# A change to a kernel

A Trainium2 kernel in raw Bass. Each change is traced through the code before it is run; then its result is given, and at the end why.

## The inputs

From the reference program:

~~~python
kernel_name = 'mk_decoder_preln_d1_seqx_r4_4e9f67'
~~~

The reference program's inputs, by name, type and shape:

~~~text
x: float32 [32, 256, 256]
ctx_1024: float32 [32, 256, 256]
fside_Bx16xSxS2_0: float32 [32, 16, 256, 256]
fside_SxS2_0: float32 [256, 256]
mask_BxS2_bf0: bool [32, 256]
L0_attn_Wq: float32 [1024, 256]
L0_attn_Wk: float32 [128, 256]
L0_attn_Wv: float32 [128, 256]
L0_attn_Wo: float32 [256, 1024]
L0_xattn_Wq: float32 [256, 256]
L0_xattn_bq: float32 [256]
L0_xattn_Wk: float32 [256, 256]
L0_xattn_bk: float32 [256]
L0_xattn_Wv: float32 [256, 256]
L0_xattn_bv: float32 [256]
L0_xattn_Wo: float32 [256, 256]
L0_xattn_bo: float32 [256]
L0_ffn_gate_w: float32 [8, 256]
L0_ffn_lb_bias: float32 [8]
L0_ffn_w1: float32 [8, 256, 256]
L0_ffn_w2: float32 [8, 256, 256]
L0_ffn_cfc: float32 [256, 256]
L0_ffn_cproj: float32 [256, 256]
~~~

## The kernel

This version passes the check below. Parts that the changes do not touch are left out, as marked.

~~~python
from contextlib import ExitStack
import concourse.bass as bass
from concourse import mybir
F32 = mybir.dt.float32
F16 = mybir.dt.float16
U32 = mybir.dt.uint32
U8 = mybir.dt.uint8
ALU = mybir.AluOpType
ACT = mybir.ActivationFunctionType
AX = mybir.AxisListType
P = 128
BATCHES, T, D = 32, 256, 256
CT = T // P
CD = D // P
AH, AD = 8, 128
BH, BD = 16, 16
NE = 8
# ... lines 18 to 23 stand in the diff
W_UP = 64.0
R_UP = 4.0
H_UP = R_UP * R_UP
MASKED = -3.0e38
# ... lines 28 to 37 stand in the diff
XO0 = WO0 + AH * D
W10 = XO0 + CD * D
W20 = W10 + NX * CD * HID
# ... lines 41 to 43 left out
NC = IO0 + NE
STAGE = 1024
# ... lines 46 to 48 left out
ORDERS = {name: order(text) for name, text in dict(
# ... lines 50 to 62 left out
    scalar="""
        c_sq:8@4 a_n:1@1 a_s:2@1 a_q:3@1 a_pt:1@1 a_n:2@1 b_o:0@3 a_s:3@1 a_pv:0@1 a_s:4@1 a_n:3@1 a_pt:2@1
        a_s:5@1 a_pv:1@1 a_n:4@1 a_s:6@1 c_ln:0@3 a_pt:3@1 a_n:5@1 c_T:0@3 b_s:0@2 a_pv:2@1 w_split:7@1 b_p:0@2
        a_pt:4@1 c_gate:0@3 b_v:0@2 c_f1:0@3 b_s:1@2 c_sq:0@3 b_p:1@2 c_f1:1@3 a_n:6@1 b_s:2@2 c_sq:1@3 b_p:2@2
# ... lines 67 to 89 stand in the diff
        b_pv:11@4 b_pv:12@4 b_kv:0@3 a_s:1@2 c_f2:7@5 b_pv:13@4 a_s:2@2 a_pt:0@2 a_q:3@2 a_s:3@2 b_pv:14@4
        b_pv:15@4 a_pt:1@2 a_pv:0@2 a_s:4@2 b_o:0@4 c_f2:8@5 a_s:5@2 b_wo:0@4 a_pt:2@2 a_s:6@2 a_pv:1@2 b_kv:1@3
        a_pt:3@2 b_s:0@3 c_T:0@4 b_s:1@3 a_pv:2@2 a_pt:4@2 c_gate:0@4 c_f1:0@4 a_s:7@2 b_s:2@3 c_f1:1@4 a_pv:3@2
# ... lines 93 to 97 left out
def after(batch, per_batch, n):
    if isinstance(batch, int):
# ... lines 100 to 106 stand in the diff
            return ctx.enter_context(nc.sbuf_tensor(name, shape, dt))
        def bank(name):
            return ctx.enter_context(nc.psum_tensor(name, [P, 512], F32))
        def sem(name):
            return ctx.enter_context(nc.semaphore(name))
        wh = sb("w_hi", [P, NW], F16)
        wl = sb("w_lo", [P, NW], F16)
        cst = sb("constants", [P, NC])
        ident = cst[:, ID0:ID0 + P]
        tri = cst[:, TRI0:TRI0 + 256]
# ... lines 117 to 119 left out
        half_mask = sb("half_mask", [P, CT * T])
        pad = sb("key_padding", [P, T // 4], U32)
        b_mask = sb("b_mask", [P, CT * T])
        bq = sb("bq", [P, CD])
        bq_half = sb("bq_half", [P, CD])
# ... lines 125 to 135 left out
        acc = sb("acc", [P, CT, D])
        ln = {}
        for st in "abc":
# ... lines 139 to 148 left out
        a_q = sb("a_qT", [P, 2, 2, T])
        a_qh = sb("a_qT_hi", [P, AH, T], F16)
        a_ql = sb("a_qT_lo", [P, AH, T], F16)
        a_t = sb("a_neg_scores", [P, 2, 384])
        a_p = sb("a_probs", [P, DEPTH, 384])
        a_pTh = sb("a_probsT_hi", [P, 2, 384], F16)
        a_pTl = sb("a_probsT_lo", [P, 2, 384], F16)
# ... lines 156 to 158 left out
        a_oh = sb("a_oT_hi", [P, AH, T], F16)
        a_ol = sb("a_oT_lo", [P, AH, T], F16)
# ... lines 161 to 166 left out
        b_q2 = sb("b_qT_hi_lo", [P, 2, CD, T], F16)
        q_stack = sb("q_stack", [P, PAIRS, T], F16)
# ... lines 169 to 183 stand in the diff
        c_r = sb("c_relu", [P, 2, 2 * T])
        c_h = sb("c_hidden", [P, 2 * T])
        c_hh = sb("c_hidden_hi", [P, 2, 2 * T], F16)
# ... lines 187 to 196 left out
        g_we = sb("g_weights", [P, CT, NE])
        ps_as, ps_apt, ps_am = bank("ps_a_scores"), bank("ps_a_probsT"), bank("ps_a_misc")
# ... lines 199 to 205 stand in the diff
        s_xln, s_xres, s_ctx = sem("x_ln_loaded"), sem("x_res_loaded"), sem("ctx_loaded")
        s_out = sem("out_stored")
# ... lines 208 to 216 left out
        s_xl = {st: sem(f"{st}_xT_lo_ready") for st in "abc"}
        a_kv_ps, a_kv_ok, a_vl_ok = sem("a_kv_in_psum"), sem("a_kv_ready"), sem("a_v_lo_ready")
        a_kh_ok, a_kl_ok = sem("a_k_hi_ready"), sem("a_k_lo_ready")
        a_q_ps, a_q_ok = sem("a_q_in_psum"), sem("a_q_ready")
        a_qh_ok, a_ql_ok = sem("a_q_hi_ready"), sem("a_q_lo_ready")
        a_s_ps, a_t_ok, a_e_ok = sem("a_scores_in_psum"), sem("a_neg_scores_ready"), sem("a_exp_ready")
        a_i_ok, a_n_ok = sem("a_inv_ready"), sem("a_probs_ready")
        a_pt_ps, a_pth_ok, a_pt_ok = sem("a_probsT_in_psum"), sem("a_probsT_hi_ready"), sem("a_probsT_ready")
        a_pv_ps, a_oh_ok, a_o_ok = sem("a_pv_in_psum"), sem("a_oT_hi_ready"), sem("a_oT_ready")
# ... lines 226 to 230 left out
        b_vh_ok, b_vl_ok = sem("b_v_hi_ready"), sem("b_v_lo_ready")
        b_k_dram, b_q_dram = sem("b_k_hi_lo_stored"), sem("b_q_hi_lo_stored")
# ... lines 233 to 239 stand in the diff
        b_oh_ok, b_o_ok = sem("b_oT_hi_ready"), sem("b_oT_ready")
        b_res_ok, b_wo_ps, x2_ok = sem("x1_bo_ready"), sem("b_wo_in_psum"), sem("x2_ready")
        c_g_ps, c_gd, c_ex = sem("c_logits_in_psum"), sem("c_gate_steps"), sem("c_gate_exp")
        c_f1_ps, c_r_ok, c_sq_ok = sem("c_hidden_in_psum"), sem("c_relu_ready"), sem("c_square_ready")
        c_hh_ok, c_h_ok = sem("c_hidden_hi_ready"), sem("c_hidden_ready")
# ... lines 245 to 253 stand in the diff
            return 16 * (n // SLOTS + 1)
# ... lines 255 to 261 left out
        def iterations(eng, engine, steps):
            for i in range(BATCHES + LAGS):
                walk(engine, steps, i)
# ... lines 265 to 283 stand in the diff
                    sp.wait_ge(s_lo, n - SLOTS + 1)
                    if n < N_PIECES:
                        a, z = pieces[n]
                        sp.dma_start(bias[:, slot, 0:z - a], wpair_d[:, a:z]).then_inc(s_stage[slot], 16)
                    else:
                        sp.dma_start(bias[:, slot, :], bias_d[n - N_PIECES]).then_inc(s_bias[slot], 16)
            def a_ln(b, _):
# ... lines 291 to 355 left out
            sp.wait_ge(s_out, 16 * BATCHES)
        @block.gpsimd
        def _(gp):
            gp.memset(minus_half[:, :], -0.5).then_inc(s_fix, 1)
            gp.memset(eps[:, :], EPS).then_inc(s_fix, 1)
# ... lines 361 to 370 stand in the diff
                    gp.wait_ge(s_var[st], after(b, 2, 2))
                    gp.tensor_tensor(L["ve"][:, :], L["mv"][:, :, 1], eps[:, :], ALU.add).then_inc(s_ve[st], 1)
                    gp.tensor_tensor(L["nmean"][:, :], zeros[:, 0:CT], L["mv"][:, :, 0],
                                     ALU.subtract).then_inc(s_ve[st], 1)
                    gp.wait_ge(s_ve[st], after(b, 2, 2))
                    gp.wait_ge(s_xn[st], after(b, 2, 0))
# ... lines 377 to 382 stand in the diff
                gp.wait_ge(a_s_ps, after(b, AH, 0))
                gp.tensor_tensor(a_kl[:, :], a_k[:, :], a_kh[:, :], ALU.subtract).then_inc(a_kl_ok, 1)
            def a_q_lo(b, r):
                gp.wait_ge(a_qh_ok, after(b, 4, r + 1))
                gp.wait_ge(a_s_ps, after(b, AH, 2 * r + 2 - AH))
# ... lines 388 to 402 left out
            def b_split_q(b, _):
# ... lines 404 to 406 left out
                gp.tensor_tensor(b_q2[:, 1, :, :], b_qf[:, :, :], b_q2[:, 0, :, :], ALU.subtract).then_inc(b_ql_ok, 1)
# ... lines 408 to 414 stand in the diff
                if j == 0:
                    gp.wait_ge(b_m_ok, after(b, 1, 1))
                if j % 2 == 0:
                    gp.wait_ge(s_bias[slot], after(b, 32, 16 * (p // SLOTS + 1)))
                part = bias[:, slot, (j % 2) * 512:(j % 2) * 512 + 512]
# ... lines 420 to 441 left out
        def _(act):
            def w_hi(n):
                a, z = pieces[n]
                act.wait_ge(s_stage[n % SLOTS], stage_count(n))
                act.activation(wh[:, a:z], bias[:, n % SLOTS, 0:z - a], ACT.Copy, scale=W_UP).then_inc(s_hi, 1)
# ... lines 447 to 456 stand in the diff
                    act.wait_ge(s_nmr[st], after(b, 1, 1))
                    act.wait_ge(s_lnT[st], after(b, 1, 0))
                    for c in range(CT):
                        act.activation(L["xn"][:, c, :], x[:, c, :], ACT.Identity, bias=L["nmr"][:, c:c + 1],
                                       scale=L["rstd"][:, c:c + 1]).then_inc(s_xn[st], 1)
                return step
            def ln_hi(st, free_sem, per_batch):
                def step(b, _):
                    L = ln[st]
                    act.wait_ge(s_lnT[st], after(b, 1, 1))
                    act.wait_ge(free_sem, after(b, per_batch, 0))
                    act.activation(L["hi"][:, :, :], ln_bank[st][:, :].rearrange("p (k t) -> p k t", k=CD),
# ... lines 469 to 474 stand in the diff
                act.wait_ge(a_pv_ps, after(b, AH, 0))
                act.activation(a_vh[:, :, :], ps_am[:, T:2 * T].rearrange("p (c d) -> p c d", c=CT), ACT.Copy,
                               scale=1.0 / W_UP).then_inc(a_kv_ok, 1)
                act.wait_ge(a_kv_ok, after(b, 2, 1))
                act.wait_ge(a_s_ps, after(b, AH, 0))
# ... lines 480 to 484 left out
            def a_s(b, h):
# ... lines 486 to 490 left out
                act.activation(a_p[:, d, 128:384], a_t[:, u, 128:384], ACT.Exp, bias=a_mx[:, u, 1:2], scale=-1.0,
                               accum_out=a_sum[:, d, 1:2]).then_inc(a_e_ok, 1)
            def a_n(b, h):
                u = h % DEPTH
                act.wait_ge(a_i_ok, after(b, AH, h + 1))
                act.activation(a_p[:, u, 0:128], a_p[:, u, 0:128], ACT.Copy, scale=a_inv[:, u, 0:1])
                act.activation(a_p[:, u, 128:384], a_p[:, u, 128:384], ACT.Copy,
                               scale=a_inv[:, u, 1:2]).then_inc(a_n_ok, 1)
# ... lines 499 to 509 stand in the diff
                for m in range(CD):
# ... lines 511 to 516 stand in the diff
                    act.activation(b_q2[:, 0, m, :], ps_c1[:, m * T:(m + 1) * T], ACT.Identity, bias=bq_half[:, m:m + 1],
                                   scale=B_HALF / W_UP).then_inc(b_qh_ok, 1)
# ... lines 519 to 541 stand in the diff
                act.wait_ge(b_wo_ps, after(b, 1, 0))
                act.activation(b_oh[:, :, :], ps_bm[:, :].rearrange("p (m t) -> p m t", m=CD),
                               ACT.Copy).then_inc(b_oh_ok, 1)
            def c_gate(b, _):
                act.wait_ge(c_gd, after(b, GATE_STEPS, 1))
                act.wait_ge(c_gd, after(b, GATE_STEPS, 0))
                act.activation(g_ex[:, :, :], g_lg[:, :, :], ACT.Exp, scale=-1.0).then_inc(c_ex, 1)
            def c_f1(b, e):
# ... lines 550 to 556 stand in the diff
                act.activation(c_hh[:, e % 2, :], c_r[:, e % 2, :], ACT.Square).then_inc(c_hh_ok, 1)
            iterations(act, "scalar", dict(w_split=w_split,
                                           a_T=ln_hi("a", a_q_ps, 4), b_T=ln_hi("b", b_q_ps, 1), c_T=ln_hi("c", c_f1_ps, NX),
                                 a_ln=ln_xn("a", x_ln), b_ln=ln_xn("b", x1), c_ln=ln_xn("c", x2),
                                 a_kv=a_kv, a_q=a_q_hi, a_s=a_s, a_n=a_n, a_pt=a_pt, a_pv=a_pv, b_kv=b_kv, b_q=b_q,
                                 b_v=b_v_hi, b_s=b_s, b_p=b_p_hi, b_o=b_o_hi, c_gate=c_gate, c_f1=c_f1, c_sq=c_sq))
        @block.vector
        def _(dve):
            def w_lo(n):
                dve.wait_ge(s_hi, n + 1)
                a, z = pieces[n]
                dve.scalar_tensor_tensor(out=wl[:, a:z], in0=bias[:, n % SLOTS, 0:z - a], scalar=W_UP,
                                         in1=wh[:, a:z], op0=ALU.mult, op1=ALU.subtract).then_inc(s_lo, 1)
# ... lines 570 to 580 stand in the diff
                    if part == 0:
# ... lines 582 to 591 left out
            def ln_lo(st):
                def step(b, _):
                    L = ln[st]
# ... lines 595 to 604 left out
            def a_kv(b, _):
                dve.wait_ge(a_kv_ok, after(b, 2, 2))
                dve.wait_ge(a_pv_ps, after(b, AH, 0))
                dve.scalar_tensor_tensor(out=a_vl[:, :, :], in0=ps_am[:, T:2 * T].rearrange("p (c d) -> p c d", c=CT),
                                         scalar=1.0 / W_UP, in1=a_vh[:, :, :], op0=ALU.mult,
                                         op1=ALU.subtract).then_inc(a_vl_ok, 1)
# ... lines 611 to 627 stand in the diff
                u = h % 2
# ... lines 629 to 637 stand in the diff
                u = h % DEPTH
                dve.wait_ge(a_e_ok, after(b, AH, h + 1))
                dve.reciprocal(a_inv[:, u, :], a_sum[:, u, :]).then_inc(a_i_ok, 1)
# ... lines 641 to 647 left out
            def b_k_copy(b, _):
                dve.wait_ge(b_kh_ok, after(b, 2, 2))
                dve.wait_ge(b_kl_ok, after(b, 1, 0))
                for m in range(CD):
                    dve.tensor_scalar(b_kf[:, m, :], ps_c1[:, m * T:(m + 1) * T], 1.0 / W_UP, bk[:, m:m + 1],
                                      ALU.mult, ALU.add).then_inc(b_kf_ok, 1)
            def b_q_copy(b, _):
                dve.wait_ge(b_qh_ok, after(b, 2, 2))
                dve.wait_ge(b_ql_ok, after(b, 1, 0))
                for m in range(CD):
# ... lines 658 to 663 stand in the diff
                    last = dve.scalar_tensor_tensor(out=b_mask[:, c * T:(c + 1) * T], in0=pad[:, :].bitcast(U8),
# ... lines 665 to 667 left out
            def b_s(b, j):
                u = j % 2
                slot = (j // 2) % SLOTS
                dve.wait_ge(b_s_ps, after(b, BH, j + 1))
                dve.wait_ge(b_c_ok, after(b, BH, j + 1))
                dve.wait_ge(b_e_ok, after(b, BH, j - 1))
# ... lines 674 to 698 stand in the diff
                dve.wait_ge(b_wo_ps, after(b, 1, 0))
                dve.tensor_tensor(b_ol[:, :, :], ps_bm[:, :].rearrange("p (m t) -> p m t", m=CD),
                                  b_oh[:, :, :], ALU.subtract).then_inc(b_o_ok, 1)
            def b_wo(b, _):
# ... lines 703 to 708 left out
            def c_gate(b, part):
# ... lines 710 to 761 left out
                else:
# ... lines 763 to 766 left out
                    last.then_inc(c_gd, 1)
            def c_f2(b, e):
# ... lines 769 to 775 stand in the diff
                dve.wait_ge(c_a_ok, after(b, NX, e))
# ... lines 777 to 783 stand in the diff
            iterations(dve, "vector", dict(w_split=w_split,
# ... lines 785 to 797 stand in the diff
            def pair_product(out, stat, mov, full=False, chunks=CD):
                parts = [("h", "h"), ("h", "l"), ("l", "h")] + ([("l", "l")] if full else [])
                for k in range(chunks):
                    for n, (s, m) in enumerate(parts):
                        last = pe.matmul(out, stat(s, k), mov(m, k), start=(k == 0 and n == 0),
                                         stop=(k == chunks - 1 and n == len(parts) - 1))
                return last
            def w(part, at, width):
                return (wh if part == "h" else wl)[:, at:at + width]
            def tokens(st):
                L = ln[st]
# ... lines 809 to 811 left out
            def ln_T(st):
                def step(b, _):
                    L = ln[st]
# ... lines 815 to 822 left out
                    for k in range(CD):
                        for c in range(CT):
                            last = pe.transpose(ln_bank[st][:, k * T + c * P:k * T + (c + 1) * P],
                                                L["xn"][:, c, k * P:(k + 1) * P], ident)
                    last.then_inc(s_lnT[st], 1)
# ... lines 828 to 833 stand in the diff
                    last = pair_product(ps_am[:, T + c * AD:T + (c + 1) * AD], lambda s, k: ta(s, k, c * P, P),
# ... lines 835 to 875 stand in the diff
                pe.wait_ge(a_o_ok, after(b, AH, AH))
# ... lines 877 to 903 left out
            def b_s(b, j):
# ... lines 905 to 932 stand in the diff
                last.then_inc(b_oT_ps, 1)
            def b_wo(b, _):
# ... lines 935 to 949 left out
            def c_f1(b, e):
                weights(b, W10 + (e + 1) * CD * HID)
# ... lines 952 to 971 stand in the diff
                last.then_inc(c_f2_ps, 1)
            iterations(pe, "tensor", dict(a_T=ln_T("a"), b_T=ln_T("b"), c_T=ln_T("c"),
                                a_kv=a_kv, a_q=a_qp, a_s=a_s, a_pt=a_pt, a_pv=a_pv, a_wo=a_wo, b_kv=b_kv, b_q=b_q,
                                b_s=b_s, b_pv=b_pv, b_o=b_o_T, b_wo=b_wo, c_gate=c_gate, c_f1=c_f1,
                                c_f2=c_f2))
def constants():
    import numpy as np
    cst = np.zeros((P, NC), np.float32)
# ... lines 980 to 991 left out
def kernel(**inputs):
# ... lines 993 to 996 left out
    def chunks(m):
# ... lines 998 to 1004 stand in the diff
    wpair += [chunks(a["L0_ffn_cproj"].T)] + [chunks(a["L0_ffn_w2"][e].T) for e in range(NE)]
    wpair += [chunks(a["L0_ffn_gate_w"].T)]
    cst = constants()
# ... lines 1008 to 1034 left out
~~~

## The check

Each version is built for the chip and then run in the instruction-level simulator with its race detector on. The run must end, and the outputs must be finite and agree with the reference within bounds. A version can fail by a data race, a semaphore race, a deadlock, NaN or inf, wrong values, a read of memory that it has not written, or a refusal by the build. The simulator fills memory that was never written with NaN and refuses most reads of bytes that still belong to an earlier tile.

## Change 1, to the kernel above

~~~diff
--- before.py
+++ after.py
@@ -18,6 +18,8 @@
 NX = NE + 1
 HID = 256
 PAIRS = BH // 2
+VW = 2 * BD + 1
+GROUPS = [(0, 6), (6, 11), (11, 16)]
 DEPTH = 4
 RING = 4
 SLOTS = 4
@@ -28,10 +30,10 @@
 EPS = 1e-5
 A_SCALE = 1.0 / float(AD) ** 0.5
 B_HALF = 0.5 / float(BD) ** 0.5
-WQ0 = 0
-WK0 = WQ0 + CD * AH * AD
+WK0 = 0
 WV0 = WK0 + CD * AD
-XQ0 = WV0 + CD * AD
+WQ0 = WV0 + CD * AD
+XQ0 = WQ0 + CD * AH * AD
 XK0 = XQ0 + CD * D
 XV0 = XK0 + CD * D
 WO0 = XV0 + CD * D
@@ -67,23 +69,22 @@
         c_f1:2@3 a_pv:3@1 a_pt:5@1 b_s:3@2 c_sq:2@3 b_p:3@2 c_f1:3@3 a_s:7@1 b_s:4@2 a_pv:4@1 b_p:4@2
         w_split:8@1 c_f1:4@3 c_sq:3@3 b_s:5@2 b_p:5@2 c_f1:5@3 a_pt:6@1 b_s:6@2 a_pv:5@1 b_p:6@2 a_n:7@1
         c_sq:4@3 b_s:7@2 c_f1:6@3 w_split:9@1 b_p:7@2 a_pv:6@1 a_pt:7@1 b_s:8@2 b_p:8@2 a_pv:7@1 w_split:10@1
-        a_ln:0@0 c_sq:5@3 b_s:9@2 b_p:9@2 c_f1:7@3 b_s:10@2 w_split:11@1 b_p:10@2 c_sq:6@3 b_s:11@2 w_split:12@1
-        b_p:11@2 a_T:0@0 w_split:13@1 c_f1:8@3 w_split:14@1 b_s:12@2 w_split:15@1 b_p:12@2 w_split:3@0 a_kv:0@0
+        w_split:0@0 w_split:1@0 a_ln:0@0 w_split:2@0 c_sq:5@3 b_s:9@2 b_p:9@2 c_f1:7@3 b_s:10@2 w_split:11@1 b_p:10@2 c_sq:6@3 b_s:11@2 w_split:12@1
+        b_p:11@2 a_T:0@0 w_split:3@0 w_split:13@1 c_f1:8@3 w_split:14@1 b_s:12@2 w_split:15@1 b_p:12@2 a_kv:0@0
         b_ln:0@1 b_s:13@2 b_p:13@2 w_split:4@0 b_T:0@1 a_q:0@0 w_split:5@0 c_sq:7@3 b_s:14@2 w_split:6@0
         b_p:14@2 b_q:0@1 a_q:1@0 b_s:15@2 b_p:15@2 a_s:0@0 b_kv:0@1 a_n:0@0 a_s:1@0 a_q:2@0 a_pt:0@0""",
     vector="""
-        w_split:3@2 b_k:0@3 c_f2:7@5 a_s:2@2 a_r:1@2 a_pt:0@2 a_q:3@2 a_s:3@2 b_n:0@4 a_r:2@2 w_split:4@2
+        w_split:3@2 b_k:0@3 c_f2:7@5 a_s:2@2 a_r:1@2 a_pt:0@2 a_q:3@2 a_s:3@2 b_n:2@4 a_r:2@2 w_split:4@2
         a_s:4@2 a_pt:1@2 b_o:0@4 c_f2:8@5 a_r:3@2 a_s:5@2 a_pv:0@2 w_split:5@2 b_wo:0@4 c_ln:0@4 a_r:4@2
         c_ln:1@4 a_s:6@2 a_pt:2@2 a_ln:0@1 b_kv:0@3 a_r:5@2 a_pv:1@2 b_s:0@3 a_pt:3@2 a_r:6@2 c_T:0@4 b_s:1@3
         c_gate:0@4 c_gate:1@4 w_split:6@2 a_pv:2@2 c_gate:2@4 b_p:0@3 c_gate:3@4 c_gate:4@4 a_pt:4@2 c_gate:5@4
         b_s:2@3 c_gate:6@4 c_gate:7@4 b_p:1@3 c_gate:8@4 c_gate:9@4 c_gate:10@4 c_gate:11@4 c_gate:12@4 b_s:3@3
-        b_p:2@3 c_f2:0@4 b_s:4@3 a_s:7@2 a_pv:3@2 a_ln:1@1 b_p:3@3 c_f2:1@4 b_s:5@3 a_pt:5@2 b_p:4@3 a_r:7@2
+        b_p:2@3 c_f2:0@4 b_s:4@3 a_s:7@2 a_pv:3@2 a_ln:1@1 w_split:0@1 w_split:1@1 b_p:3@3 c_f2:1@4 b_s:5@3 a_pt:5@2 b_p:4@3 a_r:7@2
         c_f2:2@4 b_s:6@3 a_pv:4@2 w_split:7@2 b_p:5@3 b_s:7@3 a_pt:6@2 a_pv:5@2 b_p:6@3 b_s:8@3 w_split:8@2
-        c_f2:3@4 b_s:9@3 b_p:7@3 a_pv:6@2 a_pt:7@2 b_s:10@3 w_split:9@2 a_pv:7@2 w_split:10@2 b_p:8@3
-        w_split:11@2 b_p:9@3 c_f2:4@4 w_split:12@2 b_s:11@3 b_p:10@3 a_wo:0@2 b_s:12@3 b_ln:0@2 b_p:11@3 a_T:0@1
+        c_f2:3@4 b_s:9@3 b_p:7@3 a_pv:6@2 a_pt:7@2 b_s:10@3 b_n:0@3 w_split:9@2 a_pv:7@2 w_split:10@2 b_p:8@3
+        w_split:11@2 b_p:9@3 c_f2:4@4 w_split:12@2 b_s:11@3 b_p:10@3 a_wo:0@2 b_s:12@3 b_ln:0@2 b_p:11@3 a_T:0@1 w_split:2@1 w_split:3@1
         b_ln:1@2 b_s:13@3 c_f2:5@4 b_p:12@3 w_split:13@2 a_kv:0@1 b_s:14@3 b_mask:0@2 a_q:0@1 b_p:13@3 b_T:0@2
-        c_f2:6@4 a_q:1@1 b_s:15@3 w_split:14@2 b_p:14@3 b_q:0@2 a_s:0@1 a_q:2@1 w_split:15@2 b_p:15@3 a_r:0@1
-        b_r:0@3 a_s:1@1""",
+        c_f2:6@4 a_q:1@1 b_s:15@3 b_n:1@3 w_split:14@2 b_p:14@3 b_q:0@2 a_s:0@1 a_q:2@1 w_split:15@2 b_p:15@3 a_r:0@1 a_s:1@1""",
     tensor="""
         a_pv:7@3 c_f2:4@5 b_s:11@4 a_wo:0@3 b_s:12@4 c_f1:8@5 a_T:0@2 b_pv:7@4 b_s:13@4 c_f2:5@5 a_kv:0@2
         b_s:14@4 b_pv:8@4 c_f2:6@5 a_q:0@2 b_T:0@3 b_pv:9@4 b_pv:10@4 b_s:15@4 a_q:1@2 b_q:0@3 a_s:0@2 a_q:2@2
@@ -100,7 +101,6 @@
         return max(batch * per_batch + n, 0)
     return batch * per_batch + n
 N_PIECES = (NW + STAGE - 1) // STAGE
-A_PIECES = -(-XQ0 // STAGE)
 def build(nc, x_d, ctx_d, bias_d, mask_d, pad_d, wpair_d, cst_d, bq_d, bk_d, bv_d, bo_d, lb_d, stk_d, out_d):
     with ExitStack() as ctx:
         def sb(name, shape, dt=F32):
@@ -169,15 +169,14 @@
         k_even = sb("k_stack_even", [P, PAIRS, T], F16)
         k_odd = sb("k_stack_odd", [P, PAIRS, T], F16)
         b_vf = sb("b_v", [P, CT, D])
-        b_vh = sb("b_v_hi", [P, CT, D], F16)
-        b_vl = sb("b_v_lo", [P, CT, D], F16)
+        b_v3 = sb("b_v_lo_hi_one", [P, CT, BH, VW + 1], F16)
         bias = sb("bias", [P, SLOTS, 2 * CT * T])
         b_t = sb("b_neg_scores", [P, 2, CT, T])
         b_p2 = sb("b_probs_hi_lo", [P, DEPTH, CT, 2, T], F16)
         b_pT = sb("b_probsT_hi_lo", [P, RING, CT, 2, CT, P], F16)
         b_mx = sb("b_neg_max", [P, 2, CT])
-        b_sum = sb("b_sum", [P, CT, BH])
         b_inv = sb("b_inv", [P, CT, BH])
+        b_a = sb("b_out_sum", [P, CT, 6, BD])
         b_o = sb("b_out", [P, CT, D])
         b_oh = sb("b_oT_hi", [P, CD, T], F16)
         b_ol = sb("b_oT_lo", [P, CD, T], F16)
@@ -199,7 +198,7 @@
         ps_bs, ps_bp, ps_bm = bank("ps_b_scores"), bank("ps_b_probs"), bank("ps_b_misc")
         ps_c1, ps_c2 = bank("ps_c_hidden"), bank("ps_c_out")
         ln_bank = {"a": ps_am, "b": ps_c1, "c": ps_c1}
-        s_cst = sem("consts_loaded")
+        s_tab, s_cst = sem("tables_loaded"), sem("consts_loaded")
         s_stage = [sem(f"stage_loaded{n}") for n in range(SLOTS)]
         s_hi, s_lo, s_fix = sem("w_hi_ready"), sem("w_lo_ready"), sem("pool_setup_ready")
         s_bias = [sem(f"bias_loaded{n}") for n in range(SLOTS)]
@@ -233,7 +232,7 @@
         b_kst_ok, b_qst_ok = sem("b_k_stack_loaded"), sem("b_q_stack_loaded")
         b_c_ok = sem("b_bias_mask_ready")
         b_s_ps, b_t_ok, b_e_ok = sem("b_scores_in_psum"), sem("b_neg_scores_ready"), sem("b_exp_ready")
-        b_i_ok = sem("b_inv_ready")
+        b_i_ok, b_ab_ok = sem("b_inv_ready"), sem("b_out_sum_ready")
         b_ph_ok, b_p_ok = sem("b_probs_hi_ready"), sem("b_probs_hi_lo_ready")
         b_pT_ok = [sem(f"b_probsT_loaded{n}") for n in range(RING)]
         b_pv_ps, b_of_ok, b_oT_ps = sem("b_pv_in_psum"), sem("b_out_ready"), sem("b_oT_in_psum")
@@ -245,9 +244,30 @@
         c_f2_ps, c_a_ok = sem("c_out_in_psum"), sem("c_acc_ready")
         s_carry = sem("carrier")
         GATE_STEPS = 18
+        def first(b):
+            return isinstance(b, int) and b == 0
+        def final(b):
+            return isinstance(b, int) and b == BATCHES - 1
+        def a_q_bank(b, r):
+            return ps_c1 if first(b) and r % 2 == 0 else ps_am
+        def a_s_bank(b, h):
+            return ps_bs if first(b) and h % 2 else ps_as
+        def a_pt_bank(b, h):
+            return ps_bp if first(b) and h % 2 else ps_apt
+        def a_pv_bank(b, h):
+            return (ps_c2 if h % 2 else ps_bm) if first(b) else ps_am
+        def b_s_bank(b, j):
+            return ps_as if final(b) and j % 2 else ps_bs
+        def b_p_bank(b, j):
+            return ps_apt if final(b) and j % 2 else ps_bp
+        def c_f1_bank(b, e):
+            return ps_am if final(b) and e % 2 else ps_c1
+        def c_f2_bank(b, e):
+            return ps_bs if final(b) and e % 2 == 0 else ps_c2
         pieces = [(n * STAGE, min(NW, (n + 1) * STAGE)) for n in range(N_PIECES)]
-        N_CONST = 7
-        FIX = 7
+        N_CONST = 6
+        CLEARED = 6
+        FIX = CLEARED + 2
         def carry_waits(eng):
             eng.sem_inc(s_carry, 1)
         def stage_count(n):
@@ -265,19 +285,19 @@
         block = ctx.enter_context(nc.Block())
         @block.sync
         def _(sp):
-            sp.dma_start(cst[:, :], cst_d).then_inc(s_cst, 16)
             sp.dma_start(x_ln[:, :, :], x_d[0]).then_inc(s_xln, 16)
+            sp.dma_start(cst[:, :], cst_d).then_inc(s_tab, 16)
+            for n in range(SLOTS):
+                a, z = pieces[n]
+                sp.dma_start(bias[:, n, 0:z - a], wpair_d[:, a:z]).then_inc(s_stage[n], 16)
+            sp.dma_start(half_mask[:, :], mask_d).then_inc(s_cst, 16)
             sp.dma_start(bq[:, :], bq_d).then_inc(s_cst, 16)
             sp.dma_start(bk[:, :], bk_d).then_inc(s_cst, 16)
             sp.dma_start(bv[:, :], bv_d).then_inc(s_cst, 16)
             sp.dma_start(bo[:, :], bo_d).then_inc(s_cst, 16)
             sp.dma_start(lb[:, :], lb_d).then_inc(s_cst, 16)
-            sp.dma_start(half_mask[:, :], mask_d).then_inc(s_cst, 16)
             sp.dma_start(ctx_f[:, :, :], ctx_d[0]).then_inc(s_ctx, 16)
             sp.dma_start(pad[:, :], pad_d[0]).then_inc(s_pad, 16)
-            for n in range(SLOTS):
-                a, z = pieces[n]
-                sp.dma_start(bias[:, n, 0:z - a], wpair_d[:, a:z]).then_inc(s_stage[n], 16)
             def w_load(b, n):
                 if isinstance(b, int) and b == 0:
                     slot = n % SLOTS
@@ -361,10 +381,12 @@
             gp.memset(zeros[:, :], 0.0).then_inc(s_fix, 1)
             gp.memset(k_even[:, :, :], 0.0).then_inc(s_fix, 1)
             gp.memset(k_odd[:, :, :], 0.0).then_inc(s_fix, 1)
-            gp.wait_ge(s_cst, 16 * N_CONST)
-            gp.tensor_scalar(half_mask[:, :], half_mask[:, :], 0.5, None, ALU.mult).then_inc(s_fix, 1)
-            gp.tensor_scalar(bq_half[:, :], bq[:, :], B_HALF, None, ALU.mult).then_inc(s_fix, 1)
-            gp.wait_ge(s_fix, FIX)
+            gp.memset(b_v3[:, :, :, 2 * BD:VW], 1.0).then_inc(s_fix, 1)
+            gp.wait_ge(s_fix, CLEARED)
+            def halves():
+                gp.wait_ge(s_cst, 16 * N_CONST)
+                gp.tensor_scalar(half_mask[:, :], half_mask[:, :], 0.5, None, ALU.mult).then_inc(s_fix, 1)
+                gp.tensor_scalar(bq_half[:, :], bq[:, :], B_HALF, None, ALU.mult).then_inc(s_fix, 1)
             def ln_rstd(st):
                 def step(b, _):
                     L = ln[st]
@@ -377,6 +399,8 @@
                     gp.tensor_tensor(L["rstd"][:, :], L["ve"][:, :], minus_half[:, :], ALU.pow).then_inc(s_rstd[st], 1)
                     gp.wait_ge(s_rstd[st], after(b, 1, 1))
                     gp.tensor_tensor(L["nmr"][:, :], L["nmean"][:, :], L["rstd"][:, :], ALU.mult).then_inc(s_nmr[st], 1)
+                    if st == "a" and isinstance(b, int) and b == 0:
+                        halves()
                 return step
             def a_kv(b, _):
                 gp.wait_ge(a_kh_ok, after(b, 1, 1))
@@ -408,7 +432,10 @@
             def b_v_lo(b, _):
                 gp.wait_ge(b_vh_ok, after(b, 1, 1))
                 gp.wait_ge(b_pv_ps, after(b, BH, 0))
-                gp.tensor_tensor(b_vl[:, :, :], b_vf[:, :, :], b_vh[:, :, :], ALU.subtract).then_inc(b_vl_ok, 1)
+                for c in range(CT):
+                    last = gp.tensor_tensor(b_v3[:, c, :, 0:BD], b_vf[:, c, :].rearrange("p (h d) -> p h d", d=BD),
+                                            b_v3[:, c, :, BD:2 * BD], ALU.subtract)
+                last.then_inc(b_vl_ok, 1)
             def b_comb(b, j):
                 p = j // 2
                 slot = p % SLOTS
@@ -447,10 +474,6 @@
             def w_split(b, n):
                 if isinstance(b, int) and b == 0:
                     w_hi(n)
-            for n in range(A_PIECES):
-                w_hi(n)
-            act.wait_ge(s_cst, 16 * N_CONST)
-            act.wait_ge(s_fix, FIX)
             def ln_xn(st, x):
                 def step(b, _):
                     L = ln[st]
@@ -469,6 +492,8 @@
                                    ACT.Copy).then_inc(s_xh[st], 1)
                 return step
             def a_kv(b, _):
+                if isinstance(b, int) and b == 0:
+                    act.wait_ge(s_tab, 16)
                 act.wait_ge(a_kv_ps, after(b, 1, 1))
                 act.wait_ge(a_kl_ok, after(b, 1, 0))
                 act.activation(a_k[:, :], ps_am[:, 0:T], ACT.Identity, bias=pe_first, scale=1.0 / W_UP).then_inc(a_kv_ok, 1)
@@ -499,11 +524,11 @@
             def a_pt(b, h):
                 act.wait_ge(a_pt_ps, after(b, AH, h + 1))
                 act.wait_ge(a_pv_ps, after(b, AH, h - 1))
-                act.activation(a_pTh[:, h % 2, :], ps_apt[:, 0:384], ACT.Copy).then_inc(a_pth_ok, 1)
+                act.activation(a_pTh[:, h % 2, :], a_pt_bank(b, h)[:, 0:384], ACT.Copy).then_inc(a_pth_ok, 1)
             def a_pv(b, h):
                 act.wait_ge(a_pv_ps, after(b, AH, h + 1))
                 act.wait_ge(a_wo_ps, after(b, 1, 0))
-                act.activation(a_oh[:, h, :], ps_am[:, 0:T], ACT.Copy).then_inc(a_oh_ok, 1)
+                act.activation(a_oh[:, h, :], a_pv_bank(b, h)[:, 0:T], ACT.Copy).then_inc(a_oh_ok, 1)
             def b_kv(b, _):
                 act.wait_ge(b_k_ps, after(b, 1, 1))
                 act.wait_ge(b_k_dram, after(b, 64, 0))
@@ -511,6 +536,9 @@
                     act.activation(b_k2[:, 0, m, :], ps_c1[:, m * T:(m + 1) * T], ACT.Identity, bias=bk[:, m:m + 1],
                                    scale=1.0 / W_UP).then_inc(b_kh_ok, 1)
             def b_q(b, _):
+                if isinstance(b, int) and b == 0:
+                    act.wait_ge(s_cst, 16 * N_CONST)
+                    act.wait_ge(s_fix, FIX)
                 act.wait_ge(b_q_ps, after(b, 1, 1))
                 act.wait_ge(b_q_dram, after(b, 64, 0))
                 for m in range(CD):
@@ -519,23 +547,25 @@
             def b_v_hi(b, _):
                 act.wait_ge(b_vf_ok, after(b, 1, 1))
                 act.wait_ge(b_pv_ps, after(b, BH, 0))
-                act.activation(b_vh[:, :, :], b_vf[:, :, :], ACT.Copy).then_inc(b_vh_ok, 1)
+                for c in range(CT):
+                    last = act.activation(b_v3[:, c, :, BD:2 * BD], b_vf[:, c, :].rearrange("p (h d) -> p h d", d=BD),
+                                          ACT.Copy)
+                last.then_inc(b_vh_ok, 1)
             def b_s(b, j):
                 u = j % 2
                 act.wait_ge(b_t_ok, after(b, BH, j + 1))
-                act.wait_ge(b_p_ok, after(b, BH, j))
-                if j == 0:
-                    act.wait_ge(b_i_ok, after(b, 1, 0))
-                act.activation(ps_bp[:, 0:T], b_t[:, u, 0, :], ACT.Exp, bias=b_mx[:, u, 0:1], scale=-1.0,
-                               accum_out=b_sum[:, 0, j:j + 1])
-                act.activation(ps_bp[:, T:2 * T], b_t[:, u, 1, :], ACT.Exp, bias=b_mx[:, u, 1:2], scale=-1.0,
-                               accum_out=b_sum[:, 1, j:j + 1]).then_inc(b_e_ok, 1)
+                if final(b) and j == 1:
+                    act.wait_ge(a_pt_ok, BATCHES * AH)
+                act.wait_ge(b_p_ok, after(b, BH, max(j - 1, 0) if final(b) else j))
+                bank_p = b_p_bank(b, j)
+                act.activation(bank_p[:, 0:T], b_t[:, u, 0, :], ACT.Exp, bias=b_mx[:, u, 0:1], scale=-1.0)
+                act.activation(bank_p[:, T:2 * T], b_t[:, u, 1, :], ACT.Exp, bias=b_mx[:, u, 1:2], scale=-1.0).then_inc(b_e_ok, 1)
             def b_p_hi(b, j):
                 act.wait_ge(b_e_ok, after(b, BH, j + 1))
                 free = b * BH + j - DEPTH
                 if free >= 0:
                     act.wait_ge(b_pT_ok[free % RING], 16 * (free // RING + 1))
-                act.activation(b_p2[:, j % DEPTH, :, 0, :], ps_bp[:, :].rearrange("p (c t) -> p c t", c=CT),
+                act.activation(b_p2[:, j % DEPTH, :, 0, :], b_p_bank(b, j)[:, :].rearrange("p (c t) -> p c t", c=CT),
                                ACT.Copy).then_inc(b_ph_ok, 1)
             def b_o_hi(b, _):
                 act.wait_ge(b_oT_ps, after(b, 1, 1))
@@ -550,7 +580,7 @@
                 act.wait_ge(c_f1_ps, after(b, NX, e + 1))
                 act.wait_ge(c_sq_ok, after(b, NX, e - 1))
                 act.wait_ge(c_hh_ok, after(b, NX, e - 1))
-                act.activation(c_r[:, e % 2, :], ps_c1[:, :], ACT.Relu, scale=R_UP / W_UP).then_inc(c_r_ok, 1)
+                act.activation(c_r[:, e % 2, :], c_f1_bank(b, e)[:, :], ACT.Relu, scale=R_UP / W_UP).then_inc(c_r_ok, 1)
             def c_sq(b, e):
                 act.wait_ge(c_r_ok, after(b, NX, e + 1))
                 act.wait_ge(c_f2_ps, after(b, NX, e - 1))
@@ -570,11 +600,6 @@
             def w_split(b, n):
                 if isinstance(b, int) and b == 0:
                     w_lo(n)
-            for n in range(A_PIECES):
-                w_lo(n)
-            dve.wait_ge(s_lo, A_PIECES)
-            dve.wait_ge(s_cst, 16 * N_CONST)
-            dve.wait_ge(s_fix, FIX)
             def ln_parts(st, x, x_ok, x_count):
                 def step(b, part):
                     L = ln[st]
@@ -611,17 +636,19 @@
             def a_pt(b, h):
                 dve.wait_ge(a_pth_ok, after(b, AH, h + 1))
                 dve.wait_ge(a_pv_ps, after(b, AH, h - 1))
-                dve.tensor_tensor(a_pTl[:, h % 2, :], ps_apt[:, 0:384], a_pTh[:, h % 2, :],
+                dve.tensor_tensor(a_pTl[:, h % 2, :], a_pt_bank(b, h)[:, 0:384], a_pTh[:, h % 2, :],
                                   ALU.subtract).then_inc(a_pt_ok, 1)
             def a_pv(b, h):
                 dve.wait_ge(a_oh_ok, after(b, AH, h + 1))
                 dve.wait_ge(a_wo_ps, after(b, 1, 0))
-                dve.tensor_tensor(a_ol[:, h, :], ps_am[:, 0:T], a_oh[:, h, :], ALU.subtract).then_inc(a_o_ok, 1)
+                dve.tensor_tensor(a_ol[:, h, :], a_pv_bank(b, h)[:, 0:T], a_oh[:, h, :], ALU.subtract).then_inc(a_o_ok, 1)
             def a_qp(b, r):
+                if isinstance(b, int) and b == 0 and r == 0:
+                    dve.wait_ge(s_tab, 16)
                 dve.wait_ge(a_q_ps, after(b, 4, r + 1))
                 dve.wait_ge(a_ql_ok, after(b, 4, r - 1))
                 for n in range(2):
-                    last = dve.scalar_tensor_tensor(out=a_q[:, r % 2, n, :], in0=ps_am[:, n * T:(n + 1) * T],
+                    last = dve.scalar_tensor_tensor(out=a_q[:, r % 2, n, :], in0=a_q_bank(b, r)[:, n * T:(n + 1) * T],
                                                     scalar=1.0 / W_UP, in1=pe_t, op0=ALU.mult, op1=ALU.add)
                 last.then_inc(a_q_ok, 1)
             def a_s(b, h):
@@ -629,9 +656,9 @@
                 dve.wait_ge(a_s_ps, after(b, AH, h + 1))
                 dve.wait_ge(a_e_ok, after(b, AH, h - 1))
                 carry_waits(dve)
-                dve.tensor_tensor_reduce(out=a_t[:, u, 0:128], in0=ps_as[:, 0:128], in1=tri[:, 128:256], scale=-A_SCALE,
+                dve.tensor_tensor_reduce(out=a_t[:, u, 0:128], in0=a_s_bank(b, h)[:, 0:128], in1=tri[:, 128:256], scale=-A_SCALE,
                                          scalar=3.0e38, op0=ALU.add, op1=ALU.min, accum_out=a_mx[:, u, 0:1])
-                dve.tensor_tensor_reduce(out=a_t[:, u, 128:384], in0=ps_as[:, 128:384], in1=tri, scale=-A_SCALE,
+                dve.tensor_tensor_reduce(out=a_t[:, u, 128:384], in0=a_s_bank(b, h)[:, 128:384], in1=tri, scale=-A_SCALE,
                                          scalar=3.0e38, op0=ALU.add, op1=ALU.min,
                                          accum_out=a_mx[:, u, 1:2]).then_inc(a_t_ok, 1)
             def a_r(b, h):
@@ -658,6 +685,9 @@
                     dve.tensor_scalar(b_qf[:, m, :], ps_c1[:, m * T:(m + 1) * T], B_HALF / W_UP, bq_half[:, m:m + 1],
                                       ALU.mult, ALU.add).then_inc(b_qf_ok, 1)
             def b_mask_row(b, _):
+                if isinstance(b, int) and b == 0:
+                    dve.wait_ge(s_cst, 16 * N_CONST)
+                    dve.wait_ge(s_fix, FIX)
                 dve.wait_ge(s_pad, after(b, 16, 16))
                 dve.wait_ge(b_c_ok, after(b, BH, 0))
                 for c in range(CT):
@@ -674,25 +704,30 @@
                 carry_waits(dve)
                 for c in range(CT):
                     at = (j % 2) * 512 + c * T
-                    last = dve.tensor_tensor_reduce(out=b_t[:, u, c, :], in0=ps_bs[:, c * T:(c + 1) * T],
+                    last = dve.tensor_tensor_reduce(out=b_t[:, u, c, :], in0=b_s_bank(b, j)[:, c * T:(c + 1) * T],
                                                     in1=bias[:, slot, at:at + T], scale=-2.0, scalar=3.0e38,
                                                     op0=ALU.add, op1=ALU.min, accum_out=b_mx[:, u, c:c + 1])
                 last.then_inc(b_t_ok, 1)
             def b_p_lo(b, j):
                 dve.wait_ge(b_ph_ok, after(b, BH, j + 1))
-                dve.tensor_tensor(b_p2[:, j % DEPTH, :, 1, :], ps_bp[:, :].rearrange("p (c t) -> p c t", c=CT),
+                dve.tensor_tensor(b_p2[:, j % DEPTH, :, 1, :], b_p_bank(b, j)[:, :].rearrange("p (c t) -> p c t", c=CT),
                                   b_p2[:, j % DEPTH, :, 0, :], ALU.subtract).then_inc(b_p_ok, 1)
-            def b_r(b, _):
-                dve.wait_ge(b_e_ok, after(b, BH, BH))
-                dve.wait_ge(b_of_ok, after(b, 1, 0))
-                dve.reciprocal(b_inv[:, :, :], b_sum[:, :, :]).then_inc(b_i_ok, 1)
-            def b_n(b, _):
-                dve.wait_ge(b_pv_ps, after(b, BH, BH))
-                dve.wait_ge(b_i_ok, after(b, 1, 1))
+            def b_n(b, g):
+                at, to = GROUPS[g]
+                part = ps_bm[:, :].rearrange("p (c t) -> p c t", c=CT)[:, :, 0:(to - at) * VW].rearrange(
+                    "p c (h w) -> p c h w", w=VW)
+                b_o4 = b_o[:, :, at * BD:to * BD].rearrange("p c (h d) -> p c h d", d=BD)
+                dve.wait_ge(b_pv_ps, after(b, BH, to))
                 dve.wait_ge(b_oT_ps, after(b, 1, 0))
-                dve.tensor_tensor(b_o[:, :, :].rearrange("p c (h d) -> p (c h) d", d=BD),
-                                  ps_bm[:, :].rearrange("p (g d) -> p g d", d=BD),
-                                  b_inv[:, :, :].rearrange("p c h -> p (c h)").unsqueeze(2).to_broadcast([P, CT * BH, BD]),
+                carry_waits(dve)
+                dve.reciprocal(b_inv[:, :, at:to], part[:, :, :, 2 * BD]).then_inc(b_i_ok, 1)
+                dve.tensor_copy(b_a[:, :, 0:to - at, :], part[:, :, :, 0:BD]).then_inc(b_i_ok, 1)
+                dve.wait_ge(b_i_ok, after(b, 6, 2 * g + 2))
+                dve.tensor_tensor(b_a[:, :, 0:to - at, :], part[:, :, :, BD:2 * BD], b_a[:, :, 0:to - at, :],
+                                  ALU.add).then_inc(b_ab_ok, 1)
+                dve.wait_ge(b_ab_ok, after(b, 3, g + 1))
+                dve.tensor_tensor(b_o4, b_a[:, :, 0:to - at, :],
+                                  b_inv[:, :, at:to].unsqueeze(3).to_broadcast([P, CT, to - at, BD]),
                                   ALU.mult).then_inc(b_of_ok, 1)
             def b_o_lo(b, _):
                 dve.wait_ge(b_oh_ok, after(b, 1, 1))
@@ -769,7 +804,7 @@
                 dve.wait_ge(c_f2_ps, after(b, NX, e + 1))
                 if e == 0:
                     dve.wait_ge(s_out, after(b, 16, 0))
-                    dve.scalar_tensor_tensor(out=acc[:, :, :], in0=ps_c2[:, :].rearrange("p (c d) -> p c d", c=CT),
+                    dve.scalar_tensor_tensor(out=acc[:, :, :], in0=c_f2_bank(b, e)[:, :].rearrange("p (c d) -> p c d", c=CT),
                                              scalar=1.0 / (W_UP * H_UP), in1=x2[:, :, :], op0=ALU.mult,
                                              op1=ALU.add).then_inc(c_a_ok, 1)
                     return
@@ -777,7 +812,7 @@
                 if e == 1:
                     dve.wait_ge(c_gd, after(b, GATE_STEPS, GATE_STEPS))
                 for c in range(CT):
-                    last = dve.scalar_tensor_tensor(out=acc[:, c, :], in0=ps_c2[:, c * D:(c + 1) * D],
+                    last = dve.scalar_tensor_tensor(out=acc[:, c, :], in0=c_f2_bank(b, e)[:, c * D:(c + 1) * D],
                                                     scalar=g_we[:, c, e - 1:e], in1=acc[:, c, :],
                                                     op0=ALU.mult, op1=ALU.add)
                 last.then_inc(c_a_ok, 1)
@@ -785,13 +820,11 @@
                                            a_ln=ln_parts("a", x_ln, s_xln, 16), b_ln=ln_parts("b", x1, x1_ok, 1),
                                  c_ln=ln_parts("c", x2, x2_ok, 1), a_T=ln_lo("a"), b_T=ln_lo("b"), c_T=ln_lo("c"),
                                  a_wo=a_wo, a_kv=a_kv, a_pt=a_pt, a_pv=a_pv, a_q=a_qp, a_s=a_s, b_kv=b_kv, b_k=b_k_copy, b_q=b_q_copy, b_mask=b_mask_row,
-                                 b_s=b_s, b_p=b_p_lo, b_n=b_n, a_r=a_r, b_r=b_r, b_o=b_o_lo, b_wo=b_wo,
+                                 b_s=b_s, b_p=b_p_lo, b_n=b_n, a_r=a_r, b_o=b_o_lo, b_wo=b_wo,
                                  c_gate=c_gate, c_f2=c_f2))
         @block.tensor
         def _(pe):
-            pe.wait_ge(s_lo, A_PIECES)
-            pe.wait_ge(s_cst, 16 * N_CONST)
-            pe.wait_ge(s_fix, FIX)
+            pe.wait_ge(s_tab, 16)
             def weights(b, end):
                 if isinstance(b, int) and b == 0:
                     pe.wait_ge(s_lo, (end + STAGE - 1) // STAGE)
@@ -828,6 +861,7 @@
                 return step
             ta, tb, tc = tokens("a"), tokens("b"), tokens("c")
             def a_kv(b, _):
+                weights(b, WQ0)
                 pe.wait_ge(s_xl["a"], after(b, 1, 1))
                 pair_product(ps_am[:, 0:T], lambda s, k: w(s, WK0 + k * AD, AD), lambda m, k: ta(m, k))
                 for c in range(CT):
@@ -835,41 +869,54 @@
                                         lambda m, k: w(m, WV0 + k * AD, AD))
                 last.then_inc(a_kv_ps, 1)
             def a_qp(b, r):
-                if r == 0:
+                weights(b, WQ0 + (AH + 2 * r + 2) * AD)
+                if first(b):
+                    if r == 0:
+                        pe.wait_ge(s_xl["a"], 1)
+                    elif r == 1:
+                        pe.wait_ge(a_vl_ok, 1)
+                    else:
+                        pe.wait_ge(a_q_ok, r - 1)
+                elif r == 0:
                     pe.wait_ge(a_vl_ok, after(b, 1, 1))
                 else:
                     pe.wait_ge(a_q_ok, after(b, 4, r))
                 for n in range(2):
                     h = 2 * r + n
-                    last = pair_product(ps_am[:, n * T:(n + 1) * T],
+                    last = pair_product(a_q_bank(b, r)[:, n * T:(n + 1) * T],
                                         lambda s, k: w(s, WQ0 + k * AH * AD + h * AD, AD), lambda m, k: ta(m, k))
                 last.then_inc(a_q_ps, 1)
             def a_s(b, h):
                 if h == 0:
                     pe.wait_ge(a_kl_ok, after(b, 1, 1))
                 pe.wait_ge(a_ql_ok, after(b, 4, h // 2 + 1))
-                pe.wait_ge(a_t_ok, after(b, AH, h))
-                for out, q0, keys in [(ps_as[:, 0:128], 0, P), (ps_as[:, 128:384], P, T)]:
+                pe.wait_ge(a_t_ok, max(h - 1, 0) if first(b) else after(b, AH, h))
+                bank_s = a_s_bank(b, h)
+                for out, q0, keys in [(bank_s[:, 0:128], 0, P), (bank_s[:, 128:384], P, T)]:
                     for n, (q, k) in enumerate([(a_qh, a_kh), (a_qh, a_kl), (a_ql, a_kh)]):
                         last = pe.matmul(out, q[:, h, q0:q0 + P], k[:, 0:keys], start=(n == 0), stop=(n == 2))
                 last.then_inc(a_s_ps, 1)
             def a_pt(b, h):
                 u = h % DEPTH
                 pe.wait_ge(a_n_ok, after(b, AH, h + 1))
-                pe.wait_ge(a_pt_ok, after(b, AH, h))
-                pe.transpose(ps_apt[:, 0:128], a_p[:, u, 0:128], ident)
-                pe.transpose(ps_apt[:, 128:256], a_p[:, u, 128:256], ident)
-                pe.transpose(ps_apt[:, 256:384], a_p[:, u, 256:384], ident).then_inc(a_pt_ps, 1)
+                pe.wait_ge(a_pt_ok, max(h - 1, 0) if first(b) else after(b, AH, h))
+                bank_t = a_pt_bank(b, h)
+                pe.transpose(bank_t[:, 0:128], a_p[:, u, 0:128], ident)
+                pe.transpose(bank_t[:, 128:256], a_p[:, u, 128:256], ident)
+                pe.transpose(bank_t[:, 256:384], a_p[:, u, 256:384], ident).then_inc(a_pt_ps, 1)
             def a_pv(b, h):
                 u = h % 2
                 pe.wait_ge(a_pt_ok, after(b, AH, h + 1))
-                if h == 0:
+                bank_v = a_pv_bank(b, h)
+                if first(b):
+                    pe.wait_ge(a_o_ok, max(h - 1, 0))
+                elif h == 0:
                     pe.wait_ge(a_q_ok, after(b, 4, 4))
                 else:
                     pe.wait_ge(a_o_ok, after(b, AH, h))
                 for n, (v, pT) in enumerate([(a_vh, a_pTh), (a_vh, a_pTl), (a_vl, a_pTh)]):
-                    pe.matmul(ps_am[:, 0:T], v[:, 0, :], pT[:, u, 0:T], start=(n == 0), stop=False)
-                    last = pe.matmul(ps_am[:, P:T], v[:, 1, :], pT[:, u, T:384], start=False, stop=(n == 2))
+                    pe.matmul(bank_v[:, 0:T], v[:, 0, :], pT[:, u, 0:T], start=(n == 0), stop=False)
+                    last = pe.matmul(bank_v[:, P:T], v[:, 1, :], pT[:, u, T:384], start=False, stop=(n == 2))
                 last.then_inc(a_pv_ps, 1)
             def a_wo(b, _):
                 weights(b, XO0)
@@ -905,28 +952,32 @@
                 if j == 0:
                     pe.wait_ge(b_qst_ok, after(b, 16, 16))
                     pe.wait_ge(b_kst_ok, after(b, 32, 32))
-                pe.wait_ge(b_t_ok, after(b, BH, j))
+                if final(b) and j == 1:
+                    pe.wait_ge(a_t_ok, BATCHES * AH)
+                pe.wait_ge(b_t_ok, after(b, BH, max(j - 1, 0) if final(b) else j))
+                bank_s = b_s_bank(b, j)
                 k = k_even if j % 2 == 0 else k_odd
                 for c in range(CT):
-                    last = pe.matmul(ps_bs[:, c * T:(c + 1) * T], q_stack[:, j // 2, c * P:(c + 1) * P], k[:, j // 2, :],
+                    last = pe.matmul(bank_s[:, c * T:(c + 1) * T], q_stack[:, j // 2, c * P:(c + 1) * P], k[:, j // 2, :],
                                      start=True, stop=True)
                 last.then_inc(b_s_ps, 1)
             def b_pv(b, j):
                 u = (b * BH + j) % RING
                 pe.wait_ge(b_pT_ok[u], 16 * ((b * BH + j) // RING + 1))
+                g = [n for n, (at, to) in enumerate(GROUPS) if at <= j < to][0]
                 if j == 0:
                     pe.wait_ge(x2_ok, after(b, 1, 0))
                     pe.wait_ge(b_vl_ok, after(b, 1, 1))
-                for c in range(CT):
-                    at = c * D + j * BD
-                    for s in range(CT):
-                        for n, (part, v) in enumerate([(0, b_vh), (0, b_vl), (1, b_vh)]):
-                            last = pe.matmul(ps_bm[:, at:at + BD], b_pT[:, u, c, part, s, :],
-                                             v[:, s, j * BD:(j + 1) * BD], start=(s == 0 and n == 0),
-                                             stop=(s == CT - 1 and n == 2))
+                elif j == GROUPS[g][0]:
+                    pe.wait_ge(b_of_ok, after(b, 3, g))
+                for c in range(CT):
+                    at = c * T + (j - GROUPS[g][0]) * VW
+                    for n, (part, v0, s) in enumerate([(0, 0, 0), (1, BD, 0), (1, BD, 1), (0, 0, 1)]):
+                        last = pe.matmul(ps_bm[:, at + v0:at + VW], b_pT[:, u, c, part, s, :], b_v3[:, s, j, v0:VW],
+                                         start=(n == 0), stop=(n == 3))
                 last.then_inc(b_pv_ps, 1)
             def b_o_T(b, _):
-                pe.wait_ge(b_of_ok, after(b, 1, 1))
+                pe.wait_ge(b_of_ok, after(b, 3, 3))
                 for m in range(CD):
                     for c in range(CT):
                         last = pe.transpose(ps_bm[:, m * T + c * P:m * T + (c + 1) * P], b_o[:, c, m * P:(m + 1) * P], ident)
@@ -952,20 +1003,25 @@
                 if e == 0:
                     pe.wait_ge(s_xl["c"], after(b, 1, 1))
                 else:
-                    pe.wait_ge(c_r_ok, after(b, NX, e))
+                    pe.wait_ge(c_r_ok, after(b, NX, e - 1 if final(b) else e))
                 for m in range(2):
-                    last = pair_product(ps_c1[:, m * T:(m + 1) * T],
+                    last = pair_product(c_f1_bank(b, e)[:, m * T:(m + 1) * T],
                                         lambda s, k: w(s, W10 + (e * CD + k) * HID + m * P, P), lambda mm, k: tc(mm, k))
                 last.then_inc(c_f1_ps, 1)
             def c_f2(b, e):
                 weights(b, W20 + (e + 1) * 2 * D)
                 pe.wait_ge(c_h_ok, after(b, NX, e + 1))
-                if e == 0:
+                if final(b):
+                    if e == 1:
+                        pe.wait_ge(c_gd, BATCHES * GATE_STEPS)
+                    elif e > 1:
+                        pe.wait_ge(c_a_ok, after(b, NX, e - 1))
+                elif e == 0:
                     pe.wait_ge(c_gd, after(b, GATE_STEPS, GATE_STEPS))
                 else:
                     pe.wait_ge(c_a_ok, after(b, NX, e))
                 for c in range(CT):
-                    last = pair_product(ps_c2[:, c * D:(c + 1) * D],
+                    last = pair_product(c_f2_bank(b, e)[:, c * D:(c + 1) * D],
                                         lambda s, m: (c_hh if s == "h" else c_hl)[:, e % 2,
                                                                                   m * T + c * P:m * T + (c + 1) * P],
                                         lambda mm, m: w(mm, W20 + (e * 2 + m) * D, D))
@@ -998,7 +1054,7 @@
         return m.reshape(-1, P, m.shape[1]).transpose(1, 0, 2).reshape(P, -1)
     rows_of = np.array([[(2 * (2 * g + m) + h) * BD + d for h in range(2) for d in range(BD) for g in range(PAIRS // CD)]
                         for m in range(CD)]).reshape(D)
-    wpair = [chunks(a["L0_attn_Wq"].T), chunks(a["L0_attn_Wk"].T), chunks(a["L0_attn_Wv"].T),
+    wpair = [chunks(a["L0_attn_Wk"].T), chunks(a["L0_attn_Wv"].T), chunks(a["L0_attn_Wq"].T),
              chunks(a["L0_xattn_Wq"].T[:, rows_of]), chunks(a["L0_xattn_Wk"].T[:, rows_of]), chunks(a["L0_xattn_Wv"].T),
              chunks(a["L0_attn_Wo"].T), chunks(a["L0_xattn_Wo"].T), chunks(a["L0_ffn_cfc"].T)]
     wpair += [chunks(a["L0_ffn_w1"][e].T) for e in range(NE)]
~~~

### Trace

1. Hunks in order.
- Constants VW = 33 and GROUPS (6+5+5 heads); weight columns reordered to K, V, Q (WK0 = 0, WV0 = 256, WQ0 = 512, XQ0 = 2560).
- Orders: scalar gains w_split 0 to 3 at lag 0; vector gains w_split 0 to 3 at lag 1, loses b_r, and b_n becomes parts 0, 1, 2.
- A_PIECES deleted. b_v3 replaces b_vh and b_vl; b_sum goes; b_a is added.
- s_tab and b_ab_ok added; bank selectors for the first and final batch; N_CONST 6, CLEARED 6, FIX 8.
- Sync: load order changed. Pool: ones memset, halves(), b_v_lo into b_v3.
- Scalar and vector: preamble splits and setup waits deleted, waits placed in steps, banks selected.
- Vector b_n: three groups with reciprocal, copy, add, multiply. Tensor: weights() waits, relaxed first/final waits, b_pv in four matmuls. Host: wpair reordered.

2. Setup counts. `gp.wait_ge(s_fix, CLEARED)`: minus_half, eps, zeros, k_even, k_odd, b_v3 give 6. halves() adds 2, making FIX = 8. The constants on s_cst are half_mask, bq, bk, bv, bo, lb: six, matching N_CONST. cst is alone on s_tab, target 16. The counts agree.

3. Who now waits for constants?
- Scalar a_kv at batch 0 waits s_tab before pe_first. Scalar b_q waits s_cst and s_fix, and b_q:0@1 stands before b_kv:0@1, so bk is covered.
- Vector a_q waits s_tab before a_s reads tri. b_mask:0@2 runs in iteration 2, ahead of b_kv:0@3 in iteration 3, so bv, bq_half and half_mask are covered.
- Tensor waits s_tab for ident. halves() runs in the first a-stage ln_rstd, which depends on vector a_ln only; no cycle shows there.

4. Weight pieces. NW: WO0 = 2560 + 3·512 = 4096, XO0 = 6144, W10 = 6656, W20 = 6656 + 4608 = 11264, then 4608 more and 16 gate columns give 15888. N_PIECES = 16, so pieces 0 to 15, each to be split once on each engine.

The old A_PIECES was ceil(2560/1024) = 3, so the preamble did pieces 0, 1, 2 and the orders did 3 to 15.

5. Scalar splits after the change: w_split:0@0, 1@0, 2@0, 3@0, 4@0, 5@0, 6@0, then 7@1 to 15@1. The old `w_split:3@0` before a_kv is deleted as the new one is added. Each piece occurs once, so s_hi climbs 1 to 16.

6. Vector splits. The added entries are `w_split:0@1 w_split:1@1` and `w_split:2@1 w_split:3@1`. The first vector line after the change still begins `w_split:3@2 b_k:0@3`. Is that the same piece for the same batch?

Lag 1 in iteration 1 is batch 0; lag 2 in iteration 2 is batch 0. The step tests only `isinstance(b, int) and b == 0`, then calls w_lo(n). So w_lo(3) runs near the end of iteration 1 and again as the first vector step of iteration 2. The bodies of order() and walk() are left out; nothing printed removes a repeat.

7. By hand from there. Pieces 0, 1, 2 bring s_lo to 3; the first w_lo(3) to 4. The second has `dve.wait_ge(s_hi, n + 1)`, that is s_hi ≥ 4, long met. It reads bias slot 3 % 4 = 3 and wh[3072:4096], rewrites wl[3072:4096], and takes s_lo to 5.

Sync, for n = 7, has slot 3 and `sp.wait_ge(s_lo, n - SLOTS + 1)`, that is s_lo ≥ 4. The first w_lo(3) meets it, and sync then starts the DMA of piece 7 into bias slot 3. Does anything order that DMA against the second read of slot 3? The vector engine waits only on s_hi ≥ 4, and sync only on s_lo ≥ 4. Neither orders the pair: a DMA write against a vector read of the same bytes.

8. The offset persists. With s_lo = 5 after the repeat, sync's n = 8 (slot 0, s_lo ≥ 5) may start while w_lo(4), still to come later in iteration 2, has not read piece 4 from slot 0. The same holds for n = 9 against w_lo(5), up to n = 15 in slot 3 (s_lo ≥ 12) against w_lo(11).

Tensor's `pe.wait_ge(s_lo, (end + STAGE - 1) // STAGE)` is likewise met one piece early where it asks for more than 4 pieces. If piece 7 lands before the repeat, wl for piece 3 (the XK and XV columns, 3072 to 4096) becomes 64·piece7 − wh(piece3), which gives wrong K and V. The count only overshoots, so no deadlock comes from it, and all s_lo increments come from the one vector queue.

9. Is the piece-3 race perhaps closed by a late sync order? The sync order is left out, but any position for w_load(7) leaves both engines with only the waits quoted. w_hi(7) needs piece 7, and scalar does w_split:7@1 in iteration 1, so a late load does not tie it to vector's repeat.

10. The remaining places.
- First-batch a_q: r = 0 in ps_c1, r = 1 in ps_am after a_vl_ok ≥ 1, r = 2 in ps_c1 after a_q_ok ≥ 1, r = 3 after a_q_ok ≥ 2. Each bank's last reader is waited for. weights() for r = 3: 512 + 16·128 = 2560 gives 3 pieces, correct.
- a_s, a_pt and a_pv at batch 0 with h − 1: alternate banks, two back, consistent.
- b_pv: a start matmul covers 33 columns, and the following three finish that region before the next start. By the Trainium skill's PSUM page, first_mm clears the bank's written bits and keeps data, so finished neighbours survive. Six heads use 198 of 256 columns.
- b_n: b_i_ok adds 2 per group (6 per batch), b_ab_ok and b_of_ok 3 per batch; the waits 2g+2, g+1 and 3 match. Each instruction has one PSUM input.
- Final batch: b_s at j = 1 waits a_t_ok, exp at j = 1 waits a_pt_ok, and c_f2 at e = 1 waits c_gd. These hold.

11. Weighing. The repeated w_lo(3) is the only fault found, and it is present on every schedule: a slot read with no order against the refill that its first run released. The race is met first, in iterations 1 to 2; wrong values in b's K and V would only follow. The forecast is a data race on the bias staging slots.

Verdict before the run: it fails with a data race (chance of passing: 4 in 100).

### Result

The version failed with a data race.

~~~text
RaceCondition: Single-core race (core 0)
READ(bias) without proper synchronization with prior op WRITE(bias) that updates stage_loaded3 to 32, but this READ only waited on stage_loaded3 >= 16. The prior op is SDMA packets on HWDGE queue of SP (qSPDynamicHW) engines 0,1,2,3,4,5,6,7,8,9,10,11,12,13,14,15 (#18 on engine 0).
Prior Instruction I-75 :  SP DMACopy wait:S[w_lo_ready]>=4 out=[dt.float32@bias_set+3072:[[4096, 128], [1, 1024]]] in=[dt.float32@in_wpair_set+7168:[[15888, 128], [1, 1024]]] queue=qSPDynamicHW mode=Copy oob_is_err=True cce_op=AluOpType.bypass single_packet=False ant_dge_precooked=True  update:S[stage_loaded3]+=16
Current Instruction I-18905 : DVE TensorScalarPtr wait:S[w_hi_ready]>=4 out=[dt.float16@w_lo_set+3072:[[15888, 128], [1, 1024]]] in=[dt.float32@bias_set+3072:[[4096, 128], [1, 1024]], 64, dt.float16@w_hi_set+3072:[[15888, 128], [1, 1024]]] op0=AluOpType.mult reverse0=False op1=AluOpType.subtract reverse1=False apply_transpose=False is_tensor_scalar_addr=False is_scalar_tensor_tensor=True is_tensor_tensor_scan=False negate_second_output=False  update:S[w_lo_ready]++1
~~~

## Trying a fix

Step 6 found the repeated w_lo(3), and step 7 the race: DVE I-18905, waiting w_hi_ready >= 4, reads bias slot 3, while SP I-75 refills it with piece 7 after w_lo_ready >= 4. One run of piece 3 must go; the new early one matches the scalar order.

~~~diff
--- before.py
+++ after.py
@@ -75,5 +75,5 @@
         b_p:14@2 b_q:0@1 a_q:1@0 b_s:15@2 b_p:15@2 a_s:0@0 b_kv:0@1 a_n:0@0 a_s:1@0 a_q:2@0 a_pt:0@0""",
     vector="""
-        w_split:3@2 b_k:0@3 c_f2:7@5 a_s:2@2 a_r:1@2 a_pt:0@2 a_q:3@2 a_s:3@2 b_n:2@4 a_r:2@2 w_split:4@2
+        b_k:0@3 c_f2:7@5 a_s:2@2 a_r:1@2 a_pt:0@2 a_q:3@2 a_s:3@2 b_n:2@4 a_r:2@2 w_split:4@2
         a_s:4@2 a_pt:1@2 b_o:0@4 c_f2:8@5 a_r:3@2 a_s:5@2 a_pv:0@2 w_split:5@2 b_wo:0@4 c_ln:0@4 a_r:4@2
         c_ln:1@4 a_s:6@2 a_pt:2@2 a_ln:0@1 b_kv:0@3 a_r:5@2 a_pv:1@2 b_s:0@3 a_pt:3@2 a_r:6@2 c_T:0@4 b_s:1@3
~~~

Vector now splits pieces 0 to 15 once each, so w_lo_ready reaches n + 1 only after piece n has been read, which restores the order for every refill and every tensor weight wait. The early w_lo(3) needs only the scalar split right after a_T:0@0, so no deadlock is expected. The remaining risk is a second fault hidden so far, in the left-out orders, the bank selectors or the grouped b_n; the printed waits for these agree. Chance of passing: 86 in 100.

The patched version passed the check.

The pass confirms the forecast: with `w_split:3@2` gone, each piece is split once on the vector engine and the race is gone. The patch cures the fault, adds no wait and keeps the early split of piece 3. Deleting the new `w_split:3@1` and keeping the later entry would also leave one run; that was not tried. The pass does not prove the bank selectors or the grouped `b_n` hunk by hunk, and the patched version was not run on a chip.

## Why change 1 failed

The deciding rule is that a staging slot may be refilled only after its last reader. It comes from sync's wait on s_lo, which counts splits and so is right only while each piece is split once. Before the change the preamble did pieces 0 to 2, and the order ran piece 3 once.

A chip could be harmed too, depending on timing: the Trainium skill's big-picture page says engines synchronize only through semaphores. If piece 7 has landed, `wl[3072:4096]` becomes 64·piece 7 − wh of piece 3 (not run).

The trace in hindsight. The trace's forecast was right. Step 6 decided it by finding piece 3 twice in the vector order, and step 7 named the DMA and the read that the message reports.

One false step: step 10, "Each instruction has one PSUM input". The last multiply of `b_n` reads `b_a` and `b_inv`, both in SBUF, so it has none.

Step 9 rests on the left-out sync order: "any position for w_load(7)" was a guess, since sync's other waits are unseen. The message settles that no wait orders this pair.

Step 8's overshoot is consistent with the code but is not in the message; the patched version lacks it, since s_lo is exact again. Step 8 stops at n = 15, though the `bias_d` branch of the same wait goes beyond.

To carry over. When setup work moves from a preamble into a step order, list each piece's index and lag per engine. Where a count of the pieces releases their slots, check that each occurs exactly once, since a repeat can both reread a slot already released and push the release count one ahead.
